# A change to a kernel

A Trainium2 kernel in raw Bass. Each change is traced through the code before it is run; then its result is given, and at the end why.

## The inputs

From the reference program:

~~~python
kernel_name = 'mk_prb_d2_jaxref_r8_669eb8'
~~~

The reference program's inputs, by name, type and shape:

~~~text
L0_attn_x: float32 [8, 256, 256]
L0_attn_Wqkv_w: float32 [288, 256]
L0_attn_Wqkv_b: float32 [288]
L0_attn_out_w: float32 [256, 256]
L0_attn_out_b: float32 [256]
L0_ffn_wq_gate: int32 [704, 256]
L0_ffn_s_gate: float32 [704]
L0_ffn_wq_up: int32 [704, 256]
L0_ffn_s_up: float32 [704]
L0_ffn_wq_down: int32 [256, 704]
L0_ffn_s_down: float32 [256]
L1_attn_wq_codes: float32 [256, 2048]
L1_attn_wq_scales: float32 [8, 2048]
L1_attn_bq: float32 [2048]
L1_attn_wk_codes: float32 [256, 2048]
L1_attn_wk_scales: float32 [8, 2048]
L1_attn_bk: float32 [2048]
L1_attn_wv_codes: float32 [256, 2048]
L1_attn_wv_scales: float32 [8, 2048]
L1_attn_bv: float32 [2048]
L1_attn_wo_codes: float32 [2048, 256]
L1_attn_wo_scales: float32 [64, 256]
L1_attn_bo: float32 [256]
L1_ffn_gate_w: float32 [16, 256]
L1_ffn_w1: float32 [16, 176, 256]
L1_ffn_w2: float32 [16, 256, 176]
L1_ffn_w3: float32 [16, 176, 256]
L1_ffn_sw1: float32 [352, 256]
L1_ffn_sw2: float32 [256, 352]
L1_ffn_sw3: float32 [352, 256]
~~~

## The kernel

This version passes the check below. Parts that the changes do not touch are left out, as marked.

~~~python
from contextlib import ExitStack
import numpy as np
import concourse.bass as bass
from concourse import mybir
F32 = mybir.dt.float32
R32 = mybir.dt.float32r
I32 = mybir.dt.int32
U32 = mybir.dt.uint32
ALU = mybir.AluOpType
ACT = mybir.ActivationFunctionType
AX = mybir.AxisListType
ds = bass.ds
P = 128
SEQS, SEQ, D = 8, 256, 256
TOKENS = SEQS * SEQ
DC = D // P
PAIR = 2 * SEQ
TURNS = TOKENS // PAIR
TP = PAIR // P
EPS = 1e-5
HEADS0, HD0 = 16, 16
QKV0 = D + 2 * HD0
# ... lines 23 to 25 left out
HEADS1, HD1 = 16, 128
FEAT = HEADS1 * HD1
# ... lines 28 to 30 left out
REP = P // HD0
SMALL = DC + 1 + 2 * len(HT) + 2 * HD0
TILES = TOKENS // P
MASKED = -1.0e30
class Signal:
    def __init__(self, sem, per_turn=0, head=0):
        self.sem, self.per_turn, self.head = sem, per_turn, head
    def at(self, turn, n):
        return turn * self.per_turn + (self.head + n)
def stage_layer0(nc, ctx, dram):
    QW = D + P + HD0
    V_AT = P - HD0
# ... lines 43 to 46 left out
    def sem(name):
        return ctx.enter_context(nc.semaphore(name))
# ... lines 49 to 52 left out
    columns = sb("columns", [P, 3, HEADS1])
# ... lines 54 to 58 left out
    s_both = sb("sT", [P, 2, len(ST), PAIR], R32)
    sT = [s_both[:, i] for i in range(2)]
    q_both = s_both[:, :, 0:DC, :]
    qT = [q_both[:, i] for i in range(2)]
    region_late = nc.sbuf_base
    xn1T = [sb(f"xn1T{i}", [P, DC, PAIR], R32) for i in range(2)]
    gated_s = sb("gated_s", [P, 2, PAIR])
# ... lines 66 to 69 left out
    lgT = sb("lgT", [2 * EXPERTS, PAIR])
# ... lines 71 to 73 left out
    xnT = [sb(f"xnT{i}", [P, DC, PAIR], R32) for i in range(2)]
# ... lines 75 to 77 left out
    gated = sb("gated", [P, 2, PAIR])
# ... lines 79 to 83 left out
    q3 = sb("q3", [P, 2, HEADS0 // DC, SEQ], R32)
    x1 = [sb("x1_even", [P, TP, D]), x1_odd]
    k3 = sb("k3", [P, 2, DC, SEQ], R32)
    codes = sb("codes", [P, AHEAD, PC])
    scales = sb("scales", [P, AHEAD, PC])
    assert nc.sbuf_base <= region_heads + 4 * HEADS0 * PAIR
    nc.sbuf_base = region_heads + 4 * HEADS0 * PAIR
# ... lines 91 to 93 left out
    hT = [sb(f"hT{i}", [P, len(HT), PAIR], R32) for i in range(2)]
# ... lines 95 to 100 left out
    w_v = sb("w_v_l0", [P, DC, 2, HD0], R32)
# ... lines 102 to 104 left out
    bv = small[:, SMALL - 2 * HD0:].rearrange("p (i d) -> p i d", i=2)
# ... lines 106 to 114 left out
    vf = sb("vf", [P, 2, 2, HD0])
    neg_max = sb("neg_max", [P, 2, 4])
    sums = sb("sums", [P, TP, HEADS0])
# ... lines 118 to 139 left out
    ps_s = [psum(f"ps_s{i}") for i in range(2)]
    ps_t = psum("ps_t")
    ps_c = psum("ps_c")
    ps_b = psum("ps_b0")
    DC_HEADS = HEADS0 // DC
    def heads_of(j, nj):
        return [c * DC_HEADS + j + a for a in range(nj) for c in range(DC)]
    turn_units = []
    for s in range(2):
        turn_units += [(s, 0, j, 2) for j in range(0, DC_HEADS, 2)]
        turn_units += [(s, 1, j, 1) for j in range(DC_HEADS)]
    NU = len(turn_units)
    units = [(p, *u) for p in range(TURNS) for u in turn_units]
    ALL = len(units)
# ... lines 154 to 161 left out
    BANKED = len(BACK[0]) - 1
# ... lines 163 to 188 left out
        for n, at in enumerate(BACK_AT[p]):
            back_at.setdefault(b + at, []).append((p, n))
    for g, item in ctx_at.items():
# ... lines 192 to 195 left out
    NI = len(order)
# ... lines 197 to 199 left out
    LAST = NI - 3
# ... lines 201 to 216 left out
    qkv_parts = [(raw_qkv[:, :, 0:D], [w[:, :, 0:D] for w in w_qkv], HD0 ** -0.5),
# ... lines 218 to 221 left out
                  *[(raw_s13[:, c, :], [w[:, c, :] for w in w_s13]) for c in range(DC)]]
    OUT_WEIGHTS, LATE_AT, LATE_LOADS = 1, 5, 6
    own = sem("dve_own")
    x_half, x_got = sem("x_half"), sem("x_got")
    qkv_in, gate_up_in, ob_in, late_in = (sem(n) for n in ("qkv_in", "gate_up_in", "ob_in", "late_in"))
    biased, scaled = sem("biased"), sem("scaled")
    filled, const_ok, pads_zero = (sem(n) for n in ("filled", "const_ok", "pads_zero"))
    qkv_high, qkv_ready, small_ok, consts_r = sem("qkv_high"), sem("qkv_ready"), sem("small_ok"), sem("consts_r")
    gate_up_ready, down_ready, late_high, late_ready = sem("gate_up_ready"), sem("down_ready"), sem("late_high"), sem("late_ready")
    var_ok = sem("var_ok")
    zero_ok = sem("zero_ok")
    cleared = sem("cleared")
    rstd_ok = sem("rstd_ok")
    ln_done = sem("ln_done")
    item_full = Signal(sem("item_full"))
    item_act = Signal(sem("item_act"))
    item_done = Signal(sem("item_done"), head=len(ps_m))
    q_out = [sem(f"q_out{s}") for s in range(2)]
    q3_got = [sem(f"q3_got{s}") for s in range(2)]
    s_full = Signal(sem("s_full"))
    max_ok = Signal(sem("max_ok"))
    p_ok = Signal(sem("p_ok"), head=2)
# ... lines 244 to 267 left out
    w_out = [Signal(sem(f"w_out{i}"), 32, 32) for i in range(2)]
    def sync(sp):
# ... lines 270 to 274 left out
        def chunk(n):
            m, half, h = n // CHUNKS, n % CHUNKS // (CHUNKS // 2), n % (CHUNKS // 2) * (PC // HD1)
# ... lines 277 to 280 left out
            for i in range(2):
                sp.dma_start(dram["w_head"][m, h:h + PC // HD1, :, i * D + half * HD1:i * D + (half + 1) * HD1].rearrange("h p n -> p h n"),
                             parts[i][:, n % 2, :].bitcast(F32).rearrange("p (h n) -> p h n", n=HD1)).then_inc(w_out[n % 2].sem, 16)
# ... lines 284 to 287 left out
        def store_q(p, c):
            sp.wait_ge(item_done.sem, item_done.at(0, number["q", p, c] + 1))
            if p:
                sp.wait_ge(q3_got[1], 64 * p)
            for s in range(2):
                sp.dma_start(dram["q_scr"][s, c].rearrange("i p t -> p i t"),
                             q_both[:, :, c, s * SEQ:(s + 1) * SEQ].bitcast(F32)).then_inc(q_out[s], 16)
        def load_q(p, s):
# ... lines 296 to 306 stand in the diff
            for i in range(2):
                sp.dma_start(dram["xn1T"][2 * p + i], xn1T[i][:].bitcast(F32).rearrange("p c n -> p (c n)")).then_inc(xT_out.sem, 16)
        def store_sum(p):
            sp.wait_ge(b_done.sem, b_done.at(0, back_count(p, BACK[p].index(PAIRS[-1]) + 1)))
            sp.dma_start(dram["x1"][p], x1[p % 2][:].rearrange("p t n -> p (t n)")).then_inc(x1_out.sem, 16)
        def store_logits(p):
            sp.wait_ge(b_done.sem, b_done.at(0, back_count(p, BACK[p].index(("logit", 0)) + 1)))
# ... lines 314 to 324 left out
        for i in range(2):
            sp.sem_inc(w_out[i].sem, 32)
# ... lines 327 to 359 left out
        for i in range(2):
            sp.wait_ge(w_out[i].sem, w_out[i].at(TURNS * CHUNKS // 2, 0))
        return store_normed, store_logits, store_sum
    def gpsimd(pool):
# ... lines 364 to 380 left out
        def split(n):
            b, a = n % 2, n % AHEAD
            pool.wait_ge(w_in[a].sem, w_in[a].at(n // AHEAD + 1, 0))
            pool.wait_ge(w_out[b].sem, w_out[b].at(n // 2, 0))
            if n < CHUNKS:
                pool.tensor_scalar(scales[:, a, :], scales[:, a, :], HD1 ** -0.5, None, ALU.mult).then_inc(scaled, 1)
# ... lines 387 to 395 left out
        def lows(items):
            for kind, p, i in items:
# ... lines 398 to 427 left out
    def scalar(act):
        act.sem_inc(p_ok.sem, 2)
        def exps(g):
# ... lines 431 to 433 left out
            for a, h in enumerate(heads_of(j, nj)):
                last = act.activation(probs[:, g % 3, a * w:(a + 1) * w], ps_s[g % 2][:, a * w:(a + 1) * w], ACT.Exp,
                                      bias=neg_max[:, g % 2, a:a + 1], scale=1.0,
                                      accum_out=sums[:, 2 * s + t, h:h + 1])
            last.then_inc(p_ok.sem, 1)
        def high_probs(g):
            act.wait_ge(t_full.sem, t_full.at(0, g + 1))
            act.wait_ge(pv_ok.sem, pv_ok.at(0, g - 1))
            act.activation(pT[0][:, g % 2, :], ps_t[:], ACT.Copy).then_inc(t_high.sem, 1)
        def high_of(item, dst, src, bias=None):
            act.wait_ge(item_full.sem, item_full.at(0, number[item] + 1))
            if bias is None:
                act.activation(dst, src, ACT.Copy).then_inc(item_act.sem, 1)
            else:
                act.activation(dst, src, ACT.Identity, bias=bias).then_inc(item_act.sem, 1)
# ... lines 449 to 475 left out
        def early_item(item):
# ... lines 477 to 479 left out
            if kind == "q":
                high_of(item, qT[0][:, i, :], bank(item)[:], bq[:, i:i + 1])
            if kind == "kv":
                act.wait_ge(item_full.sem, item_full.at(0, number[item] + 1))
                act.activation(k3[0:P // DC, i, 0, :], bank(item)[0:P // DC, 0:SEQ], ACT.Identity, bias=bk[0:P // DC])
                act.activation(k3[P // DC:P, i, 1, :], bank(item)[P // DC:P, 0:SEQ], ACT.Identity, bias=bk[P // DC:P])\
# ... lines 486 to 499 left out
        def step(g):
            if 2 <= g < ALL + 2:
                high_probs(g - 2)
            if g < ALL:
                exps(g)
# ... lines 505 to 512 left out
            if g in sums_at:
                p, i = sums_at[g]
                act.wait_ge(rinv_ok.sem, rinv_ok.at(0, TP * p + i + 1))
                act.activation(rinv_wide[:].rearrange("p (h d) -> p h d", h=HEADS0),
                               rinv[:].unsqueeze(2).to_broadcast([P, HEADS0, HD0]), ACT.Copy).then_inc(wide_ok.sem, 1)
# ... lines 518 to 539 left out
    def vector(dve):
# ... lines 541 to 545 left out
        def count(ins):
            linked[0] += 1
            ins.then_inc(own, 1)
        def settle():
            dve.wait_ge(own, linked[0])
# ... lines 551 to 569 left out
        def low_of(item, dst, src, high, bias=None):
            dve.wait_ge(item_act.sem, item_act.at(0, act_number[item] + 1))
            if bias is None:
                dve.tensor_tensor(dst, src, high.bitcast(F32), ALU.subtract).then_inc(item_done.sem, 1)
            else:
                dve.scalar_tensor_tensor(out=dst, in0=src, scalar=bias, in1=high.bitcast(F32), op0=ALU.add,
# ... lines 576 to 617 left out
        def keys_values(item):
            s, out = item[2], bank(item)
            dve.wait_ge(item_act.sem, item_act.at(0, act_number[item] + 1))
            for c in range(DC):
                low_rows = slice(c * P // DC + 2 * HD0, (c + 1) * P // DC)
                dve.scalar_tensor_tensor(out=k3[low_rows, s, c, :], in0=out[low_rows, 0:SEQ], scalar=bk[low_rows],
                                         in1=k3[low_rows, s, c, :].bitcast(F32), op0=ALU.add, op1=ALU.subtract)
            by_part = out[:, SEQ:SEQ + 4 * HD0].rearrange("p (t i d) -> p i t d", t=2, i=2)
# ... lines 626 to 631 left out
        def early_item(item):
# ... lines 633 to 635 left out
            if kind == "q":
                low_of(item, qT[1][:, i, :], bank(item)[:], qT[0][:, i, :], bq[:, i:i + 1])
# ... lines 638 to 673 left out
        for n, (raw, (high, low), scale) in enumerate(qkv_parts):
            dve.wait_ge(qkv_high, n + 1)
            dve.scalar_tensor_tensor(out=low, in0=raw, scalar=scale, in1=high.bitcast(F32), op0=ALU.mult, op1=ALU.subtract)\
                .then_inc(qkv_ready, 1)
        dve.wait_ge(qkv_in, 32)
        dve.tensor_scalar(bq, bq, HD0 ** -0.5, None, ALU.mult).then_inc(small_ok, 1)
# ... lines 680 to 689 left out
        def step(g):
            if g < ALL:
                nh = DC * units[g][4]
                dve.wait_ge(s_full.sem, s_full.at(0, g + 1))
                dve.tensor_reduce(neg_max[:, g % 2, 0:nh], ps_s[g % 2][:].rearrange("p (h k) -> p h k", h=nh), AX.X,
                                  ALU.max, negate=True).then_inc(max_ok.sem, 1)
            if 2 <= g < ALL + 2:
                dve.wait_ge(t_high.sem, t_high.at(0, g - 1))
                dve.tensor_tensor(pT[1][:, g % 2, :], ps_t[:], pT[0][:, g % 2, :].bitcast(F32), ALU.subtract)\
# ... lines 699 to 702 left out
            if g in sums_at:
                p, i = sums_at[g]
                dve.wait_ge(p_ok.sem, p_ok.at(0, p * NU + group_end[i] + 1))
                dve.reciprocal(rinv[:], sums[:, i, :]).then_inc(rinv_ok.sem, 1)
# ... lines 707 to 711 left out
            if g in ln_at:
                p, half = ln_at[g]
                own_half = slice(half * TP // 2, (half + 1) * TP // 2)
                normalise(half * TP // 2, tiles_of(x_in[:, p % 2])[own_half], tiles_of(xn)[own_half], ln_done)
# ... lines 716 to 735 left out
            if LATE_AT < g <= LATE_AT + len(late_parts):
                n = g - LATE_AT - 1
                raw, (high, low) = late_parts[n]
                dve.wait_ge(late_high, n + 1)
                dve.tensor_tensor(low, raw, high.bitcast(F32), ALU.subtract).then_inc(late_ready, 1)
# ... lines 741 to 743 left out
    def tensor(pe):
        pe.sem_inc(pv_ok.sem, 2)
        def product3(out, lhs, rhs, start, stop):
            for n, (i, j) in enumerate(((0, 0), (0, 1), (1, 0))):
                last = pe.matmul(out, lhs[i], rhs[j], start=start and n == 0, stop=stop and n == 2, skip_group_check=True)
            return last
        def shared(p, n):
# ... lines 751 to 761 left out
            if kind == "ffs":
                at = (i % 2) * SHARED + ST[i // 2]
                for c in range(DC):
                    last = product3(out[:], [w[:, c, at:at + P] for w in w_s13], [x[:, c, :] for x in xn1T],
# ... lines 766 to 770 left out
            else:
                for t in range(2):
                    for m in range(len(ST)):
                        last = product3(out[:, t * D:(t + 1) * D], [x[:, m, (2 * i + t) * P:(2 * i + t + 1) * P] for x in sT],
# ... lines 775 to 782 left out
        def full(last):
            last.then_inc(item_full.sem, 1)
        def scores(g):
            p, s, t, j, nj = units[g]
            nh, w = DC * nj, (t + 1) * P
            out = ps_s[g % 2]
            if g == 0:
# ... lines 790 to 796 stand in the diff
            for a in range(nj):
                last = pe.matmul(out[:, a * DC * w:(a + 1) * DC * w].rearrange("p (c k) -> p c k", c=DC),
                                 q3[:, s, j + a, t * P:(t + 1) * P], k3[:, s, :, 0:w],
                                 start=False, stop=(a == nj - 1), skip_group_check=True)
            last.then_inc(s_full.sem, 1)
        def transposes(g):
            pe.wait_ge(p_ok.sem, p_ok.at(0, g + 1))
            pe.wait_ge(t_low.sem, t_low.at(0, g))
            for b in range(4):
                last = pe.transpose(ps_t[:, b * P:(b + 1) * P], probs[:, g % 3, b * P:(b + 1) * P], ident[:])
            last.then_inc(t_full.sem, 1)
        def context(g):
# ... lines 809 to 812 left out
            for a in range(nj):
                at = V_AT - (j + a) * HD0
                for k in range(t + 1):
                    high, low = (x[:, g % 2, :].rearrange("q (a c k n) -> q a k c n", a=nj, c=DC, k=t + 1)[:, a, k] for x in pT)
                    vh, vl = (v_wide[:, (i * TP + 2 * s + k) * P + at:][:, 0:P] for i in range(2))
                    first, end = j + a + k == 0, (j + a == DC_HEADS - 1 and k == t)
                    out = ps_c[:, 0:D].rearrange("q (c n) -> q c n", c=DC)
                    pe.matmul(out, vh, high, start=first, stop=False, skip_group_check=True)
                    pe.matmul(out, vh, low, start=False, stop=False, skip_group_check=True)
                    last = pe.matmul(out, vl, high, start=False, stop=end, skip_group_check=True)
            last.then_inc(pv_ok.sem, 1)
        def item_work(item):
# ... lines 825 to 850 left out
            if kind == "q":
                for c in range(DC):
                    last = product3(out[:], [w[:, c, i * P:(i + 1) * P] for w in w_qkv], [x[:, c, :] for x in xnT],
                                    c == 0, c == DC - 1)
            if kind == "kv":
                for c in range(DC):
                    product3(out[:, 0:SEQ], [w[:, c, D:D + P] for w in w_qkv],
                             [x[:, c, i * SEQ:(i + 1) * SEQ] for x in xnT], c == 0, False)
                for t in range(2):
                    for c in range(DC):
                        for a in range(2):
                            last = pe.matmul(out[:, SEQ + t * 2 * HD0:SEQ + (t + 1) * 2 * HD0],
# ... lines 863 to 877 left out
            if kind == "out":
                for c in range(DC):
                    product3(out[:, 0:D], [x[:, i, c, :] for x in cT], [w[:, c, :] for w in w_o], c == 0, False)
# ... lines 881 to 894 left out
        def step(g):
            if g < ALL:
                scores(g)
# ... lines 898 to 911 left out
    return dict(sync=sync, gpsimd=gpsimd, scalar=scalar, vector=vector, tensor=tensor, steps=ALL, flushed=END,
                banks=(ps_m, ps_s, ps_t, ps_c, ps_b), ident=ident, columns=columns, neg_max=neg_max_a, sums=sums_a,
                regions=(region_back, region_main, region_heads, region_top),
                items=(item_done.sem, item_done.at(0, LAST), item_done.at(0, LAST + 1), item_done.at(0, NI)),
                exps=(p_ok.sem, p_ok.at(0, ALL)), halves=(t_low.sem, t_low.at(0, ALL)),
                back=(b_done.sem, b_done.at(0, BANKED * TURNS)),
# ... lines 918 to 926 left out
def stage_second(nc, ctx, dram, layer):
    H = HEADS1
    G = TURNS * H
    FIRST_EXPERT = 16
# ... lines 931 to 935 left out
    DOWN = 2 * D
    V_PIECES = ((0, 2), (2, 6), (6, 10), (10, H))
    O_PIECES = ((0, 4), (4, 8), (8, 12), (12, H))
    def phase(n):
        kind = "XDHU"[n % 4]
        j = (n - {"X": 0, "U": 3, "H": 6, "D": 9}[kind]) // 4
        return (kind, j) if 0 <= j < SLOT_TILES else (None, 0)
# ... lines 943 to 950 stand in the diff
    def sb(name, shape, dt=F32):
        return nc.alloc_sbuf_tensor(name, shape, dt)
    def sem(name):
        return ctx.enter_context(nc.semaphore(name))
    region_back, region_main, region_heads, region_top = layer["regions"]
    ident, columns, neg_max, sums = layer["ident"], layer["columns"], layer["neg_max"], layer["sums"]
    nc.sbuf_base = region_main
    w_qk = [sb(f"w_qk{a}", [P, 2, W_HEAD], R32) for a in range(2)]
    xT = [[sb(f"xTa0_{i}", [P, DC, PAIR], R32) for i in range(2)]]
    w_v = [sb(f"w_v{i}", [P, DC, FEAT], R32) for i in range(2)]
    assert nc.sbuf_base == region_heads
    qT = [sb(f"qTa{i}", [P, PAIR], R32) for i in range(2)]
    kT = [sb(f"kTa{i}", [P, PAIR], R32) for i in range(2)]
    v = [sb(f"v{i}", [P, TP, 2 * HD1], R32) for i in range(2)]
    probs = sb("probs_a", [P, 2, 2, SEQ])
    pT = [sb(f"pTa{i}", [P, 2, 512], R32) for i in range(2)]
    oT = [sb(f"oT{i}", [P, PAIR], R32) for i in range(2)]
    xT.append([sb(f"xTa1_{i}", [P, DC, PAIR], R32) for i in range(2)])
    w_out = [sb(f"w_out{i}", [P, 2, H // 2 * D], R32) for i in range(2)]
# ... lines 970 to 972 left out
    xe = sb("xe", [P, TILES, D])
# ... lines 974 to 977 left out
    slots = [sb(f"slot{k}", [P, TILES], I32) for k in range(TOP_K)]
# ... lines 979 to 1001 left out
    before = sb("before", [P, P], R32)
# ... lines 1003 to 1018 left out
    (bank_q, bank_k, bank_y), ps_s, ps_t0, ps_t1, ps_y0 = layer["banks"]
    ps_t, ps_y = [ps_t0, ps_t1], [ps_y0, bank_y]
    SLOT_BANK = (ps_s[0], ps_s[1], bank_q, bank_q, ps_t[1], ps_t[1], ps_s[0], ps_s[1], ps_s[0], ps_s[1], bank_k, ps_t[1])
# ... lines 1022 to 1025 left out
    o_got = [sem(f"o_got{i}") for i in range(len(O_PIECES))]
# ... lines 1027 to 1029 left out
    q_full, k_full, o_full, v_full, y_done = sem("q_full"), sem("k_full"), sem("o_full"), sem("v_full"), sem("y_done")
    q_high, k_high, v_high, o_high = sem("q_high"), sem("k_high"), sem("v_high"), sem("o_high")
    q_done, k_done, v_done, o_done = sem("q_done"), sem("k_done"), sem("v_done"), sem("o_done")
    s_full, max_ok, exp_ok, rinv_ok, p_ok = sem("sa_full"), sem("maxa_ok"), sem("exp_ok"), sem("rinv_aok"), sem("pa_ok")
    t_full, t_high, t_low = sem("ta_full"), sem("ta_high"), sem("ta_low")
    bo_ok, xo_ok, xe_ok, x2_out = sem("bo_ok"), sem("xo_ok"), sem("xe_ok"), sem("x2_out")
# ... lines 1036 to 1038 left out
    turned, lg_taken, shifted, exp_done, own = sem("turned_r"), sem("lg_taken"), sem("shifted"), sem("exp_done"), sem("own_r")
# ... lines 1040 to 1052 left out
    def _(sp):
        store_normed, store_logits, store_sum = layer["sync"](sp)
        def load_head(g):
            sp.dma_start(w_qk[g % 2][:].bitcast(F32), dram["w_head"][0:2, g % H].rearrange("m p n -> p m n")).then_inc(w_got[g % 2], 16)
# ... lines 1057 to 1059 left out
        def resident(to, m, h0, h1, got):
            for i in range(2):
                for c in range(DC):
                    at = i * D + c * HD1
                    sp.dma_start(to[i][:, c, h0 * HD1:h1 * HD1].bitcast(F32).rearrange("p (h n) -> p h n", n=HD1),
                                 dram["w_head"][m, h0:h1, :, at:at + HD1].rearrange("h p n -> p h n")).then_inc(got, 16)
# ... lines 1066 to 1090 left out
        def store(u):
            sp.dma_start(dram["out"].rearrange("(u t p) n -> u p t n", t=TP, p=P)[u], xe[:, u * TP:(u + 1) * TP, :]).then_inc(x2_out, 16)
        sp.dma_start(columns[:], dram["b_columns"]).then_inc(cols_got, 16)
# ... lines 1094 to 1097 left out
        for g in range(G):
            if g + 2 < G:
                sp.wait_ge(k_full, g + 1)
                load_head(g + 2)
            if g == 0:
                store_normed(TURNS - 1)
                sp.wait_ge(layer["items"][0], layer["items"][3])
                resident(w_out, 3, *O_PIECES[0], o_got[0])
                resident(w_v, 2, *V_PIECES[1], v_got[1])
            if g == 1:
                store_logits(TURNS - 1)
                sp.wait_ge(*layer["logits_out"])
                sp.dma_start(lgT[:].rearrange("p (u n) -> p u n", u=TURNS), dram["logits"].rearrange("u p n -> p u n")).then_inc(lg_got, 16)
                resident(w_out, 3, *O_PIECES[1], o_got[1])
# ... lines 1112 to 1114 left out
            if g == 3:
                resident(w_out, 3, *O_PIECES[2], o_got[2])
            if g == 4:
                resident(w_v, 2, *V_PIECES[3], v_got[3])
            if g == 5:
                resident(w_out, 3, *O_PIECES[3], o_got[3])
            if g == 6:
                sp.wait_ge(*layer["normed_out"])
                sp.wait_ge(*layer["turned_out"])
                sp.dma_start(rows[:].rearrange("p (u t) n -> p u (t n)", u=TURNS), dram["xn1"].rearrange("u p n -> p u n")).then_inc(rows_got, 16)
            if g == 7:
                sp.wait_ge(*layer["sums_out"])
                sp.wait_ge(turned, 1)
                sp.dma_start(bo[:], dram["bo"].rearrange("(a n) -> a n", a=1).partition_broadcast(P)).then_inc(xe_got, 16)
                sp.dma_start(xe[:].rearrange("p (u t) n -> p u (t n)", u=TURNS), dram["x1"].rearrange("u p n -> p u n")).then_inc(xe_got, 16)
            if g % H == H // 2 and g // H + 1 < TURNS:
                if g >= H:
                    sp.wait_ge(v_full, g // H * H)
                load_x(g // H + 1)
            if g == FIRST_EXPERT - 2:
                sp.wait_ge(expert_ok, 1)
                for j in range(2):
                    load_up(j)
                    load_down(j)
                sp.wait_ge(sent, 16 * TILES * TOP_K)
                for j in range(3):
                    load_rows(j)
            if g >= FIRST_EXPERT:
                for i in range(6):
                    after_slot(slot(g, i))
        for u in range(TURNS):
            sp.wait_ge(xe_ok, TP * TOP_K * (u + 1))
            if u == TURNS - 1:
                sp.wait_ge(xo_ok, 2 * TURNS)
            store(u)
        sp.wait_ge(x2_out, 16 * TURNS)
    @block.gpsimd
    def _(pool):
        layer["gpsimd"](pool)
        pool.wait_ge(*layer["back"])
        pool.memset(before_f[:], 1.0).then_inc(made, 1)
        pool.memset(all_f[:], 1.0).then_inc(made, 1)
        pool.iota(falling[:], [[-1, EXPERTS]], base=EXPERTS, channel_multiplier=0, allow_small_or_imprecise_dtypes=True)\
            .then_inc(made, 1)
        pool.iota(tile_no[:], [[1, SLOT_TILES]], base=0, channel_multiplier=0, allow_small_or_imprecise_dtypes=True)\
            .then_inc(made, 1)
        pool.wait_ge(made, 4)
# ... lines 1162 to 1170 left out
        for t in range(TILES):
            pool.tensor_tensor(xe[:, t, :], xe[:, t, :], bo[:], ALU.add).then_inc(bo_ok, 1)
# ... lines 1173 to 1196 left out
        for t in range(TILES):
            if t % TP == 0 and t // TP < TURNS - 1:
                pool.wait_ge(xo_ok, 2 * (t // TP + 1))
# ... lines 1200 to 1203 left out
            for k in range(TOP_K):
# ... lines 1205 to 1207 left out
                pool.tensor_tensor(xe[:, t, :], xe[:, t, :], ex[k][:, t % RING, :], ALU.add).then_inc(xe_ok, 1)
# ... lines 1209 to 1213 left out
    def _(act):
        l0_step = layer["scalar"](act)
        l0_step(layer["steps"])
# ... lines 1217 to 1222 left out
        def after_slot(n):
# ... lines 1224 to 1230 left out
            if kind == "H":
# ... lines 1232 to 1245 left out
        for g in range(G + 1):
            now, back, odd, h = g < G, g >= 1, g % 2, g % H
            E = FIRST_EXPERT <= g < G
            if now:
                act.wait_ge(q_full, g + 1)
                act.activation(qT[0][:], bank_q[:], ACT.Identity, bias=columns[:, 0, h:h + 1]).then_inc(q_high, 1)
                if E:
                    after_slot(slot(g, 0))
                flush(l0_step, g, 0)
                act.wait_ge(k_full, g + 1)
                act.activation(kT[0][:], bank_k[:], ACT.Identity, bias=columns[:, 1, h:h + 1]).then_inc(k_high, 1)
                if E:
                    after_slot(slot(g, 1))
                flush(l0_step, g, 1)
            if back:
                for s in range(2):
                    act.wait_ge(t_full, 2 * (g - 1) + s + 1)
                    act.activation(pT[0][:, s, :], ps_t[s][:], ACT.Copy).then_inc(t_high, 1)
# ... lines 1264 to 1269 stand in the diff
                    after_slot(slot(g, 3))
                flush(l0_step, g, 3)
            if now:
                for s in range(2):
                    act.wait_ge(max_ok, 2 * g + s + 1)
                    for t in range(2):
                        last = act.activation(probs[:, s, t, :], ps_s[s][:, t * SEQ:(t + 1) * SEQ], ACT.Exp,
                                              bias=neg_max[:, s, t:t + 1], scale=1.0, accum_out=sums[:, s, t:t + 1])
                    last.then_inc(exp_ok, 1)
                if E:
                    after_slot(slot(g, 4 if odd else 3))
                flush(l0_step, g, 4 if odd else 3)
            if E and not odd:
                after_slot(slot(g, 4))
            if back:
                act.wait_ge(o_full, g)
                act.activation(oT[0][:], ps_t[0][:], ACT.Identity, bias=columns[:, 2, (g - 1) % H:(g - 1) % H + 1]).then_inc(o_high, 1)
            if E and odd:
                after_slot(slot(g, 5))
            flush(l0_step, g, 5 if odd else 4)
            if now and not odd:
                take_v(g)
                if E:
                    after_slot(slot(g, 5))
                flush(l0_step, g, 5)
            if g == FIRST_ROUTE:
                act.wait_ge(made, 5)
                act.activation(before[:], before_f[:], ACT.Copy).then_inc(cast, 1)
# ... lines 1298 to 1301 left out
            if g == FIRST_EXPERT - 1:
                weight_high(0)
    @block.vector
    def _(dve):
        l0_step = layer["vector"](dve)
        dve.wait_ge(cols_got, 16)
        dve.tensor_scalar(columns[:, 0, :], columns[:, 0, :], HD1 ** -0.5, None, ALU.mult).then_inc(cols_ok, 1)
        def low(dst, src, high, bias, signal):
            dve.scalar_tensor_tensor(out=dst, in0=src, scalar=bias, in1=high.bitcast(F32), op0=ALU.add,
                                     op1=ALU.subtract).then_inc(signal, 1)
        def after_slot(n):
# ... lines 1313 to 1329 left out
            if kind == "H":
# ... lines 1331 to 1341 left out
        def link(ins):
            steps[0] += 1
            ins.then_inc(own, 1)
            dve.wait_ge(own, steps[0])
# ... lines 1346 to 1350 left out
        ps_lg = ps_t[1][:].rearrange("p (t i e) -> p t i e", t=TILES, i=2)
# ... lines 1352 to 1375 left out
        def routing(part):
# ... lines 1377 to 1397 left out
            if part == 7:
                dve.wait_ge(summed, 1)
                link(dve.tensor_copy(flat(rank), ps_t[1][:, 0:n_rank]))
                dve.tensor_copy(flat(totals[0]), ps_t[1][:, n_rank:2 * n_rank]).then_inc(rank_taken, 1)
# ... lines 1402 to 1433 left out
        l0_step(layer["steps"])
        for g in range(G + 2):
            now, back, odd, h = g < G, 1 <= g <= G, g % 2, g % H
            E = FIRST_EXPERT <= g < G
            if now:
                dve.wait_ge(q_high, g + 1)
                low(qT[1][:], bank_q[:], qT[0][:], columns[:, 0, h:h + 1], q_done)
                if E:
                    after_slot(slot(g, 0))
                flush(l0_step, g, 0)
                dve.wait_ge(k_high, g + 1)
                low(kT[1][:], bank_k[:], kT[0][:], columns[:, 1, h:h + 1], k_done)
                if E:
                    after_slot(slot(g, 1))
                flush(l0_step, g, 1)
            if back:
                for s in range(2):
                    dve.wait_ge(t_high, 2 * (g - 1) + s + 1)
                    dve.tensor_tensor(pT[1][:, s, :], ps_t[s][:], pT[0][:, s, :].bitcast(F32), ALU.subtract).then_inc(t_low, 1)
# ... lines 1453 to 1458 stand in the diff
            if g >= H and h == 1:
                u = g // H - 1
                dve.wait_ge(y_done, H * (u + 1))
                dve.wait_ge(bo_ok, TILES)
                if u == TURNS - 1:
                    dve.wait_ge(xe_ok, TOP_K * TILES)
                for b in range(2):
                    at = u * TP + 2 * b
                    dve.tensor_tensor(xe[:, at:at + 2, :].rearrange("p t n -> p (t n)"),
                                      xe[:, at:at + 2, :].rearrange("p t n -> p (t n)"), ps_y[b][:], ALU.add).then_inc(xo_ok, 1)
            if now:
                for s in range(2):
                    dve.wait_ge(s_full, 2 * g + s + 1)
                    dve.tensor_reduce(neg_max[:, s, :], ps_s[s][:].rearrange("p (t k) -> p t k", t=2), AX.X, ALU.max,
                                      negate=True).then_inc(max_ok, 1)
                if FIRST_ROUTE <= g <= LAST_ROUTE:
                    routing(2 * (g - FIRST_ROUTE))
                for s in range(2):
                    dve.wait_ge(exp_ok, 2 * g + s + 1)
                    dve.reciprocal(ps_s[s][:, 0:2], sums[:, s, :]).then_inc(rinv_ok, 1)
                    dve.wait_ge(rinv_ok, 2 * g + s + 1)
                    dve.tensor_tensor(probs[:, s], probs[:, s], ps_s[s][:, 0:2].unsqueeze(2).to_broadcast([P, 2, SEQ]), ALU.mult)\
                        .then_inc(p_ok, 1)
                if E:
                    after_slot(slot(g, 4 if odd else 3))
                flush(l0_step, g, 4 if odd else 3)
            if E and not odd:
                after_slot(slot(g, 4))
            if back:
                dve.wait_ge(o_high, g)
                low(oT[1][:], ps_t[0][:], oT[0][:], columns[:, 2, (g - 1) % H:(g - 1) % H + 1], o_done)
            if E and odd:
                after_slot(slot(g, 5))
            flush(l0_step, g, 5 if odd else 4)
            if now and not odd:
                take_v(g)
                flush(l0_step, g, 5)
            if g == FIRST_ROUTE - 1:
                take_logits()
            if FIRST_ROUTE <= g < LAST_ROUTE:
                routing(2 * (g - FIRST_ROUTE) + 1)
    @block.tensor
    def _(pe):
        def product3(out, lhs, rhs, start, stop):
            for n, (i, j) in enumerate(((0, 0), (0, 1), (1, 0))):
                last = pe.matmul(out, lhs[i], rhs[j], start=start and n == 0, stop=stop and n == 2, skip_group_check=True)
            return last
        def project(out, g, m, signal):
            for c in range(DC):
                w = [w_qk[g % 2][:, m, i * D + c * HD1:i * D + (c + 1) * HD1] for i in range(2)]
                last = product3(out[:], w, [x[:, c, :] for x in xT[g // H % 2]], c == 0, c == DC - 1)
            last.then_inc(signal, 1)
        def project_v(g):
            a, pair = g % 2, g % H // 2 * 2
            if a:
                pe.wait_ge(q_done, g + 1)
            else:
                pe.wait_ge(k_done, g + 1)
            if g < H:
# ... lines 1518 to 1520 left out
            for n in range(2):
                t = 2 * a + n
                for c in range(DC):
                    last = product3((bank_k, bank_q)[a][:, n * 2 * HD1:(n + 1) * 2 * HD1], [x[:, c, t * P:(t + 1) * P] for x in xT[g // H % 2]],
                                    [w[:, c, pair * HD1:(pair + 2) * HD1] for w in w_v], c == 0, c == DC - 1)
            last.then_inc(v_full, 1)
        def released(n):
            kind, j = phase(n)
            if kind == "X":
                pe.wait_ge(ex_low, j + 1)
            if kind == "U":
                pe.wait_ge(h_ok, 2 * (j + 1))
            if kind == "H":
                pe.wait_ge(h_low, 2 * (j + 1))
            if kind == "D":
                pe.wait_ge(y_ok, j + 1)
        loaded = {}
        def expert_phase(n):
# ... lines 1539 to 1545 left out
            if kind == "U":
                pe.wait_ge(ex_low, j + 1)
                pe.wait_ge(up_ok, j + 1)
                for c in range(DC):
                    last = product3(out[:, 0:2 * INTER], [x[:, c * P:(c + 1) * P] for x in xeT],
                                    [w[:, j % 2, c * 2 * INTER:(c + 1) * 2 * INTER] for w in we_up], c == 0, c == DC - 1)
                last.then_inc(u_full, 1)
            if kind == "H":
                pe.wait_ge(h_ok, 2 * (j + 1))
                for c in range(2):
                    last = pe.transpose(out[:, c * P:(c + 1) * P], h_f[:, c * P:(c + 1) * P], ident[:])
                last.then_inc(h_full, 1)
            if kind == "D":
                pe.wait_ge(h_low, 2 * (j + 1))
                pe.wait_ge(down_ok, j + 1)
                product3(out[:, 0:D], [x[:, 0:P] for x in hT], [w[:, j % 2, 0:D] for w in we_down], True, False)
# ... lines 1562 to 1567 stand in the diff
            now, back, odd, h = g < G, 1 <= g <= G, g % 2, g % H
            E = FIRST_EXPERT <= g < G
            if now:
                if h == 0:
                    pe.wait_ge(x_got[g // H % 2], 32 * (g // H // 2 + 1))
                pe.wait_ge(w_got[odd], 16 * (g // 2 + 1))
                if g - 1 - odd >= 0:
                    pe.wait_ge(v_done, g - odd)
                if E and odd:
                    released(slot(g - 1, 3))
                if g == 0:
                    pe.wait_ge(layer["items"][0], layer["items"][1])
                project(bank_q, g, 0, q_full)
                if E:
                    pe.wait_ge(p_ok, 2 * (g - 1) + 1)
                    expert_phase(slot(g, 0))
                flush(l0_step, g, 0)
                if g - 2 + odd >= 0:
                    pe.wait_ge(v_done, g - 1 + odd)
                if E and not odd:
                    released(slot(g - 1, 4))
                project(bank_k, g, 1, k_full)
                if E:
                    pe.wait_ge(p_ok, 2 * (g - 1) + 2)
                    expert_phase(slot(g, 1))
                flush(l0_step, g, 1)
            if back:
                for s in range(2):
                    pe.wait_ge(p_ok, 2 * (g - 1) + s + 1)
                    if g >= 2:
                        pe.wait_ge(t_low, 2 * (g - 2) + s + 1)
                        if s == 0:
                            pe.wait_ge(o_done, g - 1)
                    if g == 1 and s == 0:
                        pe.wait_ge(*layer["halves"])
                    if g == 1 and s == 1:
                        pe.wait_ge(layer["items"][0], layer["items"][2])
                    if s == 1:
# ... lines 1606 to 1609 left out
                        if g > FIRST_EXPERT:
                            released(slot(g - 1, 5))
                    for k in range(2):
                        for t in range(2):
                            last = pe.transpose(ps_t[s][:, (2 * k + t) * P:(2 * k + t + 1) * P],
                                                probs[:, s, t, k * P:(k + 1) * P], ident[:])
                    last.then_inc(t_full, 1)
            if E:
                if odd:
                    released(slot(g, 0))
                else:
                    pe.wait_ge(q_done, g + 1)
                expert_phase(slot(g, 2))
            flush(l0_step, g, 2)
            if now and odd:
                project_v(g)
                if E:
# ... lines 1627 to 1663 stand in the diff
                    released(slot(g, 2))
                    expert_phase(slot(g, 3))
                flush(l0_step, g, 4 if odd else 3)
            if back:
                b = 1 - odd
                pe.wait_ge(v_done, g + odd)
                for s in range(2):
                    pe.wait_ge(t_low, 2 * (g - 1) + s + 1)
                    for k in range(2):
                        last = product3(ps_t[0][:, s * SEQ:(s + 1) * SEQ], [x[:, 2 * s + k, b * HD1:(b + 1) * HD1] for x in v],
                                        [x[:, s, k * SEQ:(k + 1) * SEQ] for x in pT], k == 0, k == 1)
                last.then_inc(o_full, 1)
                if g == FIRST_ROUTE - 1:
                    pe.wait_ge(lg_got, 16)
                    for t in range(TILES):
                        last = pe.transpose(ps_t[1][:, t * 2 * EXPERTS:(t + 1) * 2 * EXPERTS], lgT[:, t * P:(t + 1) * P],
                                            ident[0:2 * EXPERTS, 0:2 * EXPERTS])
                    last.then_inc(turned, 1)
                if g == RANK_STEP:
                    pe.wait_ge(cast, 2)
                    pe.wait_ge(chosen_ok, 1)
                    n = TILES * EXPERTS
                    marks = chosen[:].rearrange("p t e -> p (t e)")
                    pe.matmul(ps_t[1][:, 0:n], before[:], marks, start=True, stop=True, skip_group_check=True)
                    pe.matmul(ps_t[1][:, n:2 * n], ones[:], marks, start=True, stop=True, skip_group_check=True).then_inc(summed, 1)
            if E and odd:
                expert_phase(slot(g, 5))
            if E and not odd:
                expert_phase(slot(g, 4))
            flush(l0_step, g, 5 if odd else 4)
            if now and not odd:
                project_v(g)
                if E:
                    released(slot(g, 4))
                    expert_phase(slot(g, 5))
                flush(l0_step, g, 5)
def program(nc, dram):
    for name, shape, dt in (
        ("q_scr", [2, DC, 2, P, SEQ], F32),
        ("xn1", [TURNS, P, TP * D], F32),
        ("xn1T", [2 * TURNS, P, DC * PAIR], F32),
# ... lines 1705 to 1708 left out
        ("logits", [TURNS, 2 * EXPERTS, PAIR], F32),
    ):
        dram[name] = nc.dram_tensor("d_" + name, shape, dt, kind="Internal").ap()
# ... lines 1712 to 1715 left out
def kernel(**inputs):
# ... lines 1717 to 1733 left out
    q_order = _np.arange(D).reshape(DC, HEADS0 // DC, HD0).transpose(0, 2, 1).reshape(D)
    wqkv, bqkv = _np.concatenate([wqkv[:, q_order], wqkv[:, D:]], 1), _np.concatenate([bqkv[q_order], bqkv[D:]])
    laid = {
        "x": g("L0_attn_x").reshape(TOKENS, D),
        "w_qkv": chunked(_np.concatenate([wqkv[:, 0:D], _np.tile(wqkv[:, D:D + HD0], (1, REP)), wqkv[:, D + HD0:]], 1)),
        "small": _np.concatenate([bqkv[0:D].reshape(DC, P).T, _np.tile(bqkv[D:D + HD0], REP).reshape(P, 1),
                                  *[_np.stack([g(f"L0_ffn_s_{n}")[at:at + P] for at in HT], 1) for n in ("gate", "up")],
                                  _np.tile(bqkv[D + HD0:], (P, 2))], 1),
# ... lines 1742 to 1748 left out
        "b_columns": _np.stack([g(f"L1_attn_b{m}").reshape(HEADS1, HD1).T for m in "qkv"], 1), "bo": g("L1_attn_bo"),
# ... lines 1750 to 1756 left out
    arrays, dram = {}, {}
    for name, a in laid.items():
        a = _np.ascontiguousarray(a)
        arrays[f"in_{name}"] = a
        dram[name] = nc.dram_tensor(f"in_{name}", a.shape, _mybir.dt.from_np(a.dtype), kind="ExternalInput").ap()
# ... lines 1762 to 1767 left out
~~~

## The check

Each version is built for the chip and then run in the instruction-level simulator with its race detector on. The run must end, and the outputs must be finite and agree with the reference within bounds. A version can fail by a data race, a semaphore race, a deadlock, NaN or inf, wrong values, a read of memory that it has not written, or a refusal by the build. The simulator fills memory that was never written with NaN and refuses most reads of bytes that still belong to an earlier tile.

## Change 1, to the kernel above

~~~diff
--- before.py
+++ after.py
@@ -296,11 +296,14 @@
             sp.wait_ge(q_out[s], 16 * DC * (p + 1))
             if p:
                 sp.wait_ge(s_full.sem, s_full.at(0, (p - 1) * NU + (s + 1) * NU // 2))
-            for c in range(DC):
-                for a in range(2):
-                    at = (2 * c + a) * 2 * HD0
-                    sp.dma_start(q3[at:at + 2 * HD0, s].bitcast(F32).rearrange("p j t -> p (j t)"),
-                                 dram["q_scr"][s, c].rearrange("i (d j) t -> (i d) (j t)", d=HD0)).then_inc(q3_got[s], 16)
+            parts_of = [(0, DC_HEADS)] if p or s else [(0, DC_HEADS // 2), (DC_HEADS // 2, DC_HEADS)]
+            for j0, j1 in parts_of:
+                for c in range(DC):
+                    for a in range(2):
+                        at = (2 * c + a) * 2 * HD0
+                        sp.dma_start(q3[at:at + 2 * HD0, s, j0:j1].bitcast(F32).rearrange("p j t -> p (j t)"),
+                                     dram["q_scr"][s, c].rearrange("i (d j) t -> (i d) (j t)", d=HD0)[:, j0 * SEQ:j1 * SEQ])\
+                            .then_inc(q3_got[s], 16)
         def store_normed(p):
             sp.wait_ge(item_done.sem, item_done.at(0, number["norm", p, TP - 1] + 1))
             sp.dma_start(dram["xn1"][p], xn1[:].rearrange("p t n -> p (t n)")).then_inc(xn1_out.sem, 16)
@@ -790,7 +793,9 @@
                 pe.wait_ge(consts_r, 2)
             if t == 0 and j == 0:
                 pe.wait_ge(item_done.sem, item_done.at(0, number["kv", p, s] + 1))
-                pe.wait_ge(q3_got[s], 64 * (p + 1))
+                pe.wait_ge(q3_got[s], 64 * (p + 1 + (p > 0 and s == 0)))
+            if g == DC_HEADS // 4:
+                pe.wait_ge(q3_got[0], 128)
             pe.wait_ge(p_ok.sem, p_ok.at(0, g - 1))
             by_head = out[:].rearrange("p (h k) -> p h k", h=nh)
             pe.matmul(by_head[:, :, t * P:w], ident_r[:], mask_r[:].unsqueeze(1).to_broadcast([P, nh, P]), start=True, stop=False, skip_group_check=True)
@@ -943,8 +948,9 @@
     def slot(g, i):
         return 12 * ((g - FIRST_EXPERT) // 2) + 6 * (g % 2) + i
     FLUSH = {(0, 0): (1,), (0, 1): (2,), (0, 3): (3,), (0, 5): (4,), (1, 0): (5,), (1, 1): (6,), (1, 2): (7,), (1, 3): (8,),
-             (1, 4): (9,), (1, 5): (10,), (2, 0): (11, 12), (2, 1): (13, 14), (2, 2): (15, 16, 17)}
+             (1, 4): (9,), (1, 5): (10,), (2, 0): (11, 12), (2, 1): (13, 14), (2, 2): (15,), (2, "sums"): (16, 17)}
     assert layer["steps"] + 18 == layer["flushed"]
+    SCORES_FIRST = (2, G - 1)
     def flush(step, g, i):
         for n in FLUSH.get((g, i), ()):
             step(layer["steps"] + n)
@@ -1264,6 +1270,7 @@
             if E:
                 after_slot(slot(g, 2))
             flush(l0_step, g, 2)
+            flush(l0_step, g, "sums")
             if now and odd:
                 take_v(g)
                 if E:
@@ -1453,6 +1460,7 @@
             if E:
                 after_slot(slot(g, 2))
             flush(l0_step, g, 2)
+            flush(l0_step, g, "sums")
             if now and odd:
                 take_v(g)
                 flush(l0_step, g, 3)
@@ -1562,6 +1570,38 @@
                 for n, w in enumerate(we_down):
                     last = pe.matmul(out[:, 0:D], hT[0][:, P:2 * P], w[:, j % 2, D:DOWN], start=False, stop=n == 1, skip_group_check=True)
                 last.then_inc(d_full, 1)
+        def outputs(g):
+            y = g - 2
+            pe.wait_ge(o_done, y + 1)
+            if y < H and y % 2 == 0 and y // 2 < len(O_PIECES):
+                pe.wait_ge(o_got[y // 2], 64)
+            if y == 0:
+                pe.wait_ge(*layer["back"])
+                pe.wait_ge(layer["items"][0], layer["items"][3])
+            if y % H == 0 and y:
+                pe.wait_ge(xo_ok, 2 * (y // H))
+            for t in range(TP):
+                last = product3(ps_y[t // 2][:, (t % 2) * D:(t % 2 + 1) * D], [o[:, t * P:(t + 1) * P] for o in oT],
+                                [w[:].rearrange("p c n -> p (c n)")[:, y % H * D:(y % H + 1) * D] for w in w_out],
+                                y % H == 0 and t % 2 == 0, y % H == H - 1 and t % 2 == 1)
+            last.then_inc(y_done, 1)
+        def scores(g):
+            E, odd = g >= FIRST_EXPERT, g % 2
+            pe.wait_ge(k_done, g + 1)
+            if g == 0:
+                pe.wait_ge(*layer["exps"])
+            for s in range(2):
+                if g:
+                    pe.wait_ge(p_ok, 2 * (g - 1) + s + 1)
+                if E and odd:
+                    released(slot(g, 2 + s))
+                if E and not odd:
+                    released(slot(g, s))
+                for t in range(2):
+                    last = product3(ps_s[s][:, t * SEQ:(t + 1) * SEQ],
+                                    [x[:, (2 * s + t) * P:(2 * s + t + 1) * P] for x in qT],
+                                    [x[:, s * SEQ:(s + 1) * SEQ] for x in kT], True, True)
+                last.then_inc(s_full, 1)
         l0_step = layer["tensor"](pe)
         l0_step(layer["steps"])
         for g in range(G + 2):
@@ -1627,37 +1667,14 @@
                     released(slot(g, 1))
                     expert_phase(slot(g, 3))
                 flush(l0_step, g, 3)
+            if now and g in SCORES_FIRST:
+                scores(g)
+            flush(l0_step, g, "sums")
             if g >= 2:
-                y = g - 2
-                pe.wait_ge(o_done, y + 1)
-                if y < H and y % 2 == 0 and y // 2 < len(O_PIECES):
-                    pe.wait_ge(o_got[y // 2], 64)
-                if y == 0:
-                    pe.wait_ge(*layer["back"])
-                    pe.wait_ge(layer["items"][0], layer["items"][3])
-                if y % H == 0 and y:
-                    pe.wait_ge(xo_ok, 2 * (y // H))
-                for t in range(TP):
-                    last = product3(ps_y[t // 2][:, (t % 2) * D:(t % 2 + 1) * D], [o[:, t * P:(t + 1) * P] for o in oT],
-                                    [w[:].rearrange("p c n -> p (c n)")[:, y % H * D:(y % H + 1) * D] for w in w_out],
-                                    y % H == 0 and t % 2 == 0, y % H == H - 1 and t % 2 == 1)
-                last.then_inc(y_done, 1)
+                outputs(g)
+            if now and g not in SCORES_FIRST:
+                scores(g)
             if now:
-                pe.wait_ge(k_done, g + 1)
-                if g == 0:
-                    pe.wait_ge(*layer["exps"])
-                for s in range(2):
-                    if g:
-                        pe.wait_ge(p_ok, 2 * (g - 1) + s + 1)
-                    if E and odd:
-                        released(slot(g, 2 + s))
-                    if E and not odd:
-                        released(slot(g, s))
-                    for t in range(2):
-                        last = product3(ps_s[s][:, t * SEQ:(t + 1) * SEQ],
-                                        [x[:, (2 * s + t) * P:(2 * s + t + 1) * P] for x in qT],
-                                        [x[:, s * SEQ:(s + 1) * SEQ] for x in kT], True, True)
-                    last.then_inc(s_full, 1)
                 if E and odd:
                     expert_phase(slot(g, 4))
                 if E and not odd:
~~~

### Trace

1. The diff, in order.
   - `load_q`: for p=0, s=0 the four DMAs into `q3` become eight, split in j at `DC_HEADS // 2`. All of them increment `q3_got[0]`. The other (p, s) keep four.
   - Layer 0 PE `scores`: the threshold becomes `64 * (p + 1 + (p > 0 and s == 0))`, and `q3_got[0] >= 128` is added at `g == DC_HEADS // 4`.
   - `FLUSH`: steps 16 and 17 move to the key `(2, "sums")`. `SCORES_FIRST = (2, G - 1)` is new.
   - ScalarE and VectorE: `flush(l0_step, g, "sums")` is added after the slot 2 flush.
   - PE: the bodies become `outputs(g)` and `scores(g)`. `scores` runs before `outputs` for g = 2 and g = 63, with the sums flush between them.

2. Shapes of the split load. `DC_HEADS` = 16/2 = 8, so the parts are (0,4) and (4,8). The destination `q3[at:at+32, s, 0:4]` is [32, 4, 256], which merges to [32, 1024]. The source view is (i d) = 32 rows of 8*256 = 2048 elements. The i stride of 128*256 = 32768 equals 16*2048, so the merge holds. The slice `j0 * SEQ:j1 * SEQ` gives 0:1024, then 1024:2048. The start rows `at` = 0, 32, 64, 96 give dim 0 a plain range. Both parts together cover all eight j, so bytes and bounds match.

3. Counts. Turn 0, s=0: 8*16 = 128. Turn 1 adds 64 and ends at 192, and the wait is 64*(1+1+1) = 192. Turn 3 (the last) ends at 320, and the wait is 64*(3+1+1) = 320. For s=1 the totals are 64, 128, up to 256, with the wait at 64*(p+1). `store_q` uses only `q3_got[1]` at 64*p, which is unchanged. The totals agree.

4. Where the second part is first needed. `turn_units` for s=0 starts with t=0, j = 0, 2, 4, 6, nj=2. Unit 0 reads j 0,1; unit 1 reads j 2,3; unit 2 reads j 4,5. `DC_HEADS // 4` = 2, so the 128 wait sits exactly before the first read of j=4. The placement is right in units.

5. Does the 64 wait at g=0 mean that the first part has landed? SP issues four DMAs for j 0:4 and then four for j 4:8. No `wait_ge` stands between them and all use `.then_inc(q3_got[s], 16)` on `q3_got[0]`. Eight DMAs are therefore in flight on one semaphore, whose end value is 128. PE at g=0 waits for 64. The Trainium skill's "DMA: Bandwidth & Descriptors" says completion is not FIFO per issuing engine. It also says that two DMAs in flight which share one semaphore can satisfy an early threshold while the earlier one has not landed, and it asks for one semaphore per in-flight slot.

6. In numbers: each copy adds 16. Value 64 can come from copies 1 to 4, but also in part from early engine completions of copies 5 to 8, while rows of partitions 96:128 of j 0:4 are still unwritten. The matmul at g=0 reads `q3[:, s, j + a, t * P:(t + 1) * P]` with j + a = 0, 1 over all 128 partitions, including copy 4's rows. Nothing else on PE covers those copies: `item_done` for "kv" counts VectorE's work on `k3`, `consts_r` counts the mask and identity, and `p_ok` counts exps. The suspicion is not closed by any line.

7. Is there a line on SP that would hold the second part back? The waits in `load_q` (`q_out[s] >= 32`, and `s_full` only `if p`) come before the loop over `parts_of`. The old form waited for 64 out of exactly 64 outstanding, which is unambiguous. Later turns are also safe: turn 1's copies for s=0 are issued after `s_full` reaches 0*NU + NU//2 = 12, which follows PE's 128 wait at g=2. So the value is 128 before they add to it, and 192 needs all four. Only the turn 0 wait at 64 is ambiguous.

8. PE order at g=2. `scores(2)` waits `k_done >= 3`, `p_ok >= 3` and then `p_ok >= 4`. VectorE raises `k_done` to 3 before its flushes (2,1), (2,2) and "sums", and `p_ok` 4 comes from g=1. Neither needs steps 16 and 17. VectorE and ScalarE run steps 16 and 17 before they consume `s_full` of g=2, and PE issues those steps right after `scores(2)`, which does not wait for max or exp of g=2. No cycle appears from this. The bodies of the layer 0 back steps are left out. `ps_s` had been handed to the second layer by `layer["exps"]` since g=0.

9. PE at g=63. G = 4*16 = 64, so 63 is odd and E. `scores(63)` calls `released(slot(63, 2))` and `released(slot(63, 3))`. Both `expert_phase` calls come before it, at the slot 2 place and after `project_v`. `outputs(63)` has y=61, waits `o_done >= 62` and writes `ps_y`. `scores` writes `ps_s`, a separate set of banks. ScalarE and VectorE wait on `o_full` of this trip only later, and `o_full` is issued after both calls, so `oT` is not overwritten before `outputs` reads it.

10. `outputs(2)`, y=0, still waits for `layer["back"]` and items[3] after the sums flush that issues steps 16 and 17 on PE. All three engines call the "sums" key, so no step is lost and the numbers stay 15, 16, 17 in order.

11. Weighing. The reordering in the second layer closes on its waits. The split load leaves one certain structural fault: PE's wait for 64 on `q3_got[0]` can be met by increments of either half of eight unordered DMAs. The data race on `q3` at g=0 follows from the same fault, while the ambiguity of the wait is present on every schedule. The forecast is a report of a semaphore race early in turn 0.

Verdict before the run: it fails with a semaphore race (chance of passing: 10 in 100).

### Result

The version failed with a semaphore race.

~~~text
SemaphoreRace: PE (I-9932) waits for semaphore $130 q3_got0 >= 64, which can be met by SP (I-76) (incremented it to 16), SP (I-77) (incremented it to 32), SP (I-78) (incremented it to 48), SP (I-79) (incremented it to 64) and also by SP (I-80) (incremented it to 80), SP (I-81) (incremented it to 96), SP (I-82) (incremented it to 112), SP (I-83) (incremented it to 128): on hardware the wait may pass after either.
~~~

## Trying a fix

Steps 5 to 7 found it. In the message, PE I-9932 waits for `q3_got0 >= 64`, and any of SP I-76 to I-83 can supply that count. The second half needs a semaphore of its own; holding it back on SP would lose the overlap.

~~~diff
--- before.py
+++ after.py
@@ -239,4 +239,5 @@
     q_out = [sem(f"q_out{s}") for s in range(2)]
     q3_got = [sem(f"q3_got{s}") for s in range(2)]
+    q3_late = sem("q3_late")
     s_full = Signal(sem("s_full"))
     max_ok = Signal(sem("max_ok"))
@@ -304,5 +305,5 @@
                         sp.dma_start(q3[at:at + 2 * HD0, s, j0:j1].bitcast(F32).rearrange("p j t -> p (j t)"),
                                      dram["q_scr"][s, c].rearrange("i (d j) t -> (i d) (j t)", d=HD0)[:, j0 * SEQ:j1 * SEQ])\
-                            .then_inc(q3_got[s], 16)
+                            .then_inc(q3_late if j0 else q3_got[s], 16)
         def store_normed(p):
             sp.wait_ge(item_done.sem, item_done.at(0, number["norm", p, TP - 1] + 1))
@@ -794,7 +795,7 @@
             if t == 0 and j == 0:
                 pe.wait_ge(item_done.sem, item_done.at(0, number["kv", p, s] + 1))
-                pe.wait_ge(q3_got[s], 64 * (p + 1 + (p > 0 and s == 0)))
+                pe.wait_ge(q3_got[s], 64 * (p + 1))
             if g == DC_HEADS // 4:
-                pe.wait_ge(q3_got[0], 128)
+                pe.wait_ge(q3_late, 64)
             pe.wait_ge(p_ok.sem, p_ok.at(0, g - 1))
             by_head = out[:].rearrange("p (h k) -> p h k", h=nh)
~~~

Four DMAs now feed each semaphore in turn 0, so each wait for 64 needs all of its own half. Later turns add 64 to `q3_got[0]`, which matches `64 * (p + 1)`, and unit 2 still waits before it reads j 4. The new risk is one more semaphore against the limit, with several allocations left out. A fault in the moved second-layer steps could also have been hidden. Both look less likely than a pass. Chance of passing: 82 in 100.

The patched version passed the check.

The pass confirms that separate totals cure the race and that `q3_late` still fits among the semaphores. The split and its early start stay, and nothing printed is given up or left to mend. The patched version was not run on a chip. The pass covers the second-layer reordering only together with the rest, so no hunk of it is proven alone.

## Why change 1 failed

The rule is in the Trainium skill's DMA page: completion is not FIFO per issuing engine, and increments from a later DMA can fill the count of an earlier one that shares its semaphore. Before the change, each wait on `q3_got[s]` equalled everything issued on it so far.

The fault is real on a chip: the first matmul on `q3` may read rows that have not landed, as the skill page reports for stale partitions.

The trace in hindsight. The forecast was right, and for the real cause. Steps 5 and 6 decided it.

Two side remarks are false. Step 8 says "VectorE and ScalarE run steps 16 and 17 before they consume `s_full`"; only VectorE waits on `s_full`, and ScalarE waits on `max_ok`. Step 9 says "ScalarE and VectorE wait on `o_full`"; VectorE waits on `o_high`. Neither changes its conclusion.

The sums 128, 192 and 320 recount correctly. Step 8 left the layer 0 step bodies open as unprinted. The patched version keeps the `SCORES_FIRST` order and the "sums" flush, and it passed, so the check found no fault in them.

To carry over. When one batch of DMAs is split so that a consumer can start on the first part, check each wait for a partial count of a semaphore that both parts increment. Such a wait is safe only where every increment that it does not count is ordered after the wait, or after the increments that it does count. Otherwise give each part its own semaphore.
